# A change to a kernel

A Trainium2 kernel in raw Bass for eight cores. Each change is traced through the code before it is run; then its result is given, and at the end why.

## The inputs

From the reference program:

~~~python
kernel_name = 'mk_vit_tower_d1_tok_img1024_r4_29ede4'
~~~

The reference program's inputs, by name, type and shape, before any split over the cores:

~~~text
x: float32 [32, 3, 256, 256]
L0_tok_scharr: float32 [2, 1, 3, 3]
L0_attn_Wq: float32 [256, 1024]
L0_attn_Wk: float32 [256, 1024]
L0_attn_Wv: float32 [256, 1024]
L0_attn_W_pre_th: float32 [16, 16]
L0_attn_W_post_th: float32 [16, 16]
L0_attn_mem_k: float32 [16, 4, 64]
L0_attn_mem_v: float32 [16, 4, 64]
L0_attn_head_scale_params: float32 [1, 16, 1, 1]
L0_attn_Wg: float32 [256, 1024]
L0_attn_bg: float32 [1024]
L0_attn_Wo: float32 [1024, 256]
L0_ffn_w1: float32 [256, 1024]
L0_ffn_b1: float32 [1024]
L0_ffn_w2: float32 [1024, 256]
L0_ffn_b2: float32 [256]
~~~

## The kernel

This version passes the check below. Parts that the changes do not touch are left out, as marked.

~~~python
from contextlib import ExitStack
import concourse.bass as bass
from concourse import mybir
F32 = mybir.dt.float32
ALU = mybir.AluOpType
ACT = mybir.ActivationFunctionType
P = 128
GRAY = (0.2989, 0.587, 0.114)
LN_EPS = 1e-5
NORM_EPS = 1e-12
QK_SCALE = 10.0
TOPK = 64
MASKED = -1e30
AHEAD = 2
WARM_UP = 10
TAKEN = -3e38
FIRST_SCHEDULE = {
    0: (("cur", "softmax"), ("first", "first_k", 1, 0), ("first", "first_sum_q", 1), ("first", "first_k", 1, 1),
        ("first", "first_turn_q", 1)),
    1: (("cur", "softmax"), ("first", "first_sum_k", 1), ("first", "dots1", 0, 4), ("first", "first_turn_k", 1),
        ("first", "dots1", 4, 6)),
    2: (("cur", "softmax"), ("first", "dots1", 6, 16)),
# ... lines 23 to 40 left out
SCHEDULE = {
# ... lines 42 to 62 left out
LAST_SCHEDULE = {
# ... lines 64 to 82 left out
OWN_STEPS = ("own_values", "own_project", "own_norm", "own_xn_t", "own_b2", "own_up", "own_down")
FIRST_STEPS = (("first_edges", 0), ("first_moments", 0), ("first_norm", 0), ("first_edges", 1), ("first_xn_t", 0),
# ... lines 85 to 89 left out
    def __init__(self, eng):
        self.eng, self.seen = eng, {}
    def __call__(self, sem, events=1):
        self.seen[sem.name] = (sem, self.seen.get(sem.name, (sem, 0))[1] + events)
        return self.seen[sem.name][1]
    def peek(self, sem, events=1):
        return self.seen.get(sem.name, (sem, 0))[1] + events
    def settle(self, *only):
        for name in [s.name for s in only] or list(self.seen):
            if name in self.seen:
                sem, events = self.seen.pop(name)
                self.eng.sem_inc(sem, -events)
def vit_layer(nc, x, scharr, Wq, Wk, Wv, W_pre, W_post, mem_k, mem_v, head_scale, Wg, bg, Wo, w1, b1, w2, b2, out):
    B, C, N, D = x.shape
    H, MEM, DH = mem_k.shape
    HD = H * DH
    KT = D // P
    TT = N // P
    FT = HD // P
    WF = w1.shape[1] // P
    J = MEM + N
    R = P // H
    NB = N // R
    NP = NB // 2
    J0 = MEM + P
    I1 = P - R
    REST = J - 2 * P
    assert H * R == P and TT == 2 and KT == 2 and 2 * DH == P and WF == FT == 8 and 0 < REST <= R
    def cols(b):
        return MEM + R * (b + 1)
    ORDER = [p for n in range(NP // 2) for p in (NP - 1 - n, n)]
    LAST_ORDER = ORDER[:5] + [6, 4, 7, 2, 5, 3, 9, 11, 8, 10, 12]
    assert NP == 16 and sorted(LAST_ORDER) == sorted(ORDER)
    FIRST_ORDER = [2, 6, 4, 3, 0, 5, 1, 15, 13, 14, 11, 12, 9, 10, 8, 7]
    assert sorted(FIRST_ORDER) == sorted(ORDER) and FIRST_ORDER[-1] == ORDER[-1] and LAST_ORDER[:AHEAD + 2] == ORDER[:AHEAD + 2]
    def later(s, n, order):
        return ((s + n) % NP, order if s + n < NP else ORDER)
    def before(s, order):
        return (s - 1, order) if s else (NP - 1, ORDER)
    def new_tile(s, order):
        return all((p < NP // 2) != (order[s] < NP // 2) for p in order[:s])
    def score_parts(p):
        n = cols(2 * p + 1)
        return [(0, (0, 1), n)] if 2 * n <= 512 else [(0, (0,), n - R), (n - R, (1,), n)]
    def plan(b):
        n = cols(b)
        if n <= TOPK:
            return "all", 0, 0
        drop = n - TOPK
        low = drop // 8 + 1
        return ("low", low, drop % 8) if low < 8 else ("top", TOPK // 8, 7)
    with ExitStack() as ctx:
        def sb(name, shape):
            return ctx.enter_context(nc.sbuf_tensor(name, shape, F32))
        def sem(name):
            return ctx.enter_context(nc.semaphore(name))
# ... lines 146 to 154 left out
        pre_mix = sb("pre_mix", [P, P])
        post_mix = sb("post_mix", [P, P])
        table_warm = sb("table_warm", [P, 1])
        future = sb("future", [P, R])
# ... lines 159 to 178 left out
        by_row = sb("by_row", [P, 2, 2, J])
        scores = sb("scores", [P, 4, 2, J])
        probs = sb("probs", [P, 2, 2, J])
        work = sb("work", [P, 2, J])
        mix_n = sb("mix_n", [P, 2, 2, P])
        pt0 = sb("pt0", [P, H, N])
        pt1 = sb("pt1", [P, H, N - I1])
        heads_t = sb("heads_t", [P, FT, N])
        stats = sb("stats", [P, TT, 6])
        mv = sb("mv", [P, 2, TT, 2])
        rstd = sb("rstd", [P, 2, TT])
        shift = sb("shift", [P, 2, TT])
        root_q = sb("root_q", [P, TT, H])
        root_k = sb("root_k", [P, TT, H])
        k_rows = sb("k_rows", [P, N])
        top8 = sb("top8", [P, 2, 2, 8])
        cut8 = sb("cut8", [P, 2, 8])
        neg_max = sb("neg_max", [P, 2, 2])
        total = sb("total", [P, 2, 2])
        inv_total = sb("inv_total", [P, 2, 2])
        halo = edge_hi[32:32 + 3 * C, 0:TT * D].rearrange("p (t d) -> p t d", t=TT)
        halo_w = edge_lo[32:32 + 3 * C]
        halo_zone = edge_hi[32:64, 0:TT * D]
        warm = probs[:, 0].rearrange("p k j -> p (k j)")[:, 0:D]
        abs_v = wide[:, 0:2, :]
        squares = {"q": wide, "k": heads_t}
# ... lines 205 to 214 left out
        banks = [ctx.enter_context(nc.psum_tensor(f"bank{i}", [P, 512], F32)) for i in range(4)]
        score_ps = [ctx.enter_context(nc.psum_tensor(f"score_ps{i}", [P, 512], F32)) for i in range(2)]
        pt_ps = [ctx.enter_context(nc.psum_tensor(f"pt_ps{i}", [P, 512], F32)) for i in range(2)]
# ... lines 218 to 237 left out
        block_step = [sem(f"block_step{k}") for k in range(2)]
        max_step = [sem(f"max_step{k}") for k in range(2)]
        sum_step = sem("sum_step")
# ... lines 241 to 279 left out
        scores_ready = sem("scores_ready")
        scores_free = sem("scores_free")
        max_ready = sem("max_ready")
        exp_ready = sem("exp_ready")
        inv_ready = sem("inv_ready")
        mix_ready = sem("mix_ready")
# ... lines 286 to 288 left out
        ONE_BANK = ("project", "xn_t", "xn2_t", "sum_q", "sum_k", "turn_q", "turn_k", "k_rows", "own_project", "own_xn_t", "own_down")
        TWO_BANKS = ("first_edges", "own_values", "own_up")
        CHUNKS = ("values", "v", "gate", "edges", "q", "k", "dots1", "dots0", "ffn_up")
        HALF_BANK = ("first_q", "first_k")
        TILE_BANK = ("mem_k", "first_xn_t", "first_sum_q", "first_sum_k", "first_turn_q", "first_turn_k", "first_k_rows")
        def units(whose, step, *part):
            if step in ONE_BANK or step == "ffn_down" and part[0] == 0:
                return [step]
            if step in TWO_BANKS:
                return [f"{step}.{n}" if whose == "own" else f"{step}.{part[0]}.{n}" for n in range(2)]
            if step in TILE_BANK:
                return [f"{step}.{part[0]}"]
            if step in HALF_BANK:
                return [f"{step}.{part[0]}.{part[1]}"]
            return [f"{'first_' if whose == 'first' else ''}{step}.{n}" for n in range(*part)] if step in CHUNKS else []
        def rotate(steps, among=(0, 1, 2, 3)):
            names = [u for step in steps for u in units(*step)]
            return {u: among[n % len(among)] for n, u in enumerate(names)}
        def slots(schedule):
            return [step for s in range(NP) for step in schedule[s]]
        FILL = [("first", *step) for step in FIRST_STEPS]
        TAIL = [("own", step, 1) for step in OWN_STEPS]
        BANK = {}
        def bank(u):
            return banks[BANK[u]]
        def run(eng, settle, prologue, background, core, after=None):
            def steps(todo, i):
                for whose, step, *part in todo:
                    background(step, None if whose == "first" else i, *part)
            def batch(first, last, i):
                order, schedule = (FIRST_ORDER, FIRST_SCHEDULE) if first else (LAST_ORDER, LAST_SCHEDULE) if last else (ORDER, SCHEDULE)
                BANK.update(rotate(slots(schedule)))
                for s in range(NP):
                    core(s, order, first, last)
                    steps(schedule[s], i)
                settle()
# ... lines 325 to 336 left out
        def hurried(step, t):
            return step == "first_norm" or step == "own_norm" and t == TT - 1
        def load_halo(eng, image):
            for dx in range(3):
                lo, hi = max(0, 1 - dx), min(D, D + 1 - dx)
                eng.dma_start(halo[dx:dx + 3 * C - 2:3, :, lo:hi], image[:, P - 1:P + 1, lo + dx - 1:hi + dx - 1]
                              ).then_inc(halo_here, 16)
        @block.sync
        def _(sp):
            tally = Tally(sp)
            def prologue():
# ... lines 348 to 372 left out
                for dst, src in ((wg_sb, Wg), (w1_sb, w1)):
                    sp.dma_start(dst[:], src.rearrange("(k p) n -> p k n", p=P)).then_inc(loaded_pe, 16)
                sp.dma_start(w2_sb[:], w2.rearrange("(k p) n -> p k n", p=P)).then_inc(loaded_pe, 16)
            def regroup(s, order):
                r = s % 2
                p = order[s]
                if new_tile(s, order):
                    sp.wait_ge(dots_ready, tally(dots_ready))
                sp.wait_ge(by_row_free[r], tally(by_row_free[r]))
                n = cols(2 * p + 1)
                for k in range(2):
                    b = 2 * p + k
                    src = dots0 if b < NB // 2 else dots1
                    i0 = R * (b % (NB // 2))
                    sp.dma_start(by_row[:, r, k, 0:n], src[i0:i0 + R, :, 0:n]).then_inc(by_row_here[r], 16)
            def background(step, i, lo=0, hi=1):
                if step == "load_x":
                    sp.wait_ge(halo_free, tally(halo_free))
                    load_halo(sp, x[i + 1])
                if step == "own_down":
                    sp.wait_ge(out_ready, tally(out_ready))
                    sp.dma_start(out[i, P * lo:P * lo + P], h_new[:, lo]).then_inc(out_stored, 16)
                if step == "add_output":
                    sp.wait_ge(out_ready, tally(out_ready))
                    sp.dma_start(out[i - 1].rearrange("(t p) d -> p t d", p=P), out_sb[:]).then_inc(out_stored, 16)
            def core(s, order, first, last):
                if s is None:
                    for n in range(AHEAD + 2):
                        regroup(n, order)
                elif s + AHEAD + 2 < NP or not last:
                    regroup(*later(s, AHEAD + 2, order))
            run(sp, tally.settle, prologue, background, core)
        @block.gpsimd
        def _(pool):
            tally = Tally(pool)
            def chain(ins):
                ins.then_inc(pool_step, 1)
                pool.wait_ge(pool_step, tally(pool_step))
            def make_gray():
                pool.wait_ge(x_here, tally(x_here, 16))
                inner = gray[:, :, 1:D + 1]
                chain(pool.tensor_scalar(inner, x_in[:, 0], GRAY[0], 1.0, ALU.mult, ALU.mult))
                for c in (1, 2):
                    chain(pool.tensor_scalar(x_in[:, c], x_in[:, c], GRAY[c], 1.0, ALU.mult, ALU.mult))
                    chain(pool.tensor_tensor(inner, inner, x_in[:, c], ALU.add))
                pool.sem_inc(gray_ready, 1)
                pool.sem_inc(x_used, 1)
# ... lines 420 to 450 left out
            def constants():
# ... lines 452 to 467 left out
                for e in range(2):
                    chain(pool.tensor_scalar(dots0[mem, 0, DH * e:DH * e + DH], dots1[mem, 5 + e, 0:DH], total[mem, 0, 1:2], 1.0,
                                             ALU.mult, ALU.mult))
                pool.sem_inc(const_pe, 1)
                pool.sem_inc(const_act, 1)
            def normalise_prepare(w, t0=0, t1=TT):
                pool.wait_ge(mv_ready, tally(mv_ready, t1 - t0))
                rs, sh = rstd[:, w, t0:t1], shift[:, w, t0:t1]
                chain(pool.tensor_scalar(rs, mv[:, w, t0:t1, 1], LN_EPS, 1.0, ALU.add, ALU.mult))
                chain(pool.tensor_tensor(rs, rs, power[:].to_broadcast([P, t1 - t0]), ALU.pow))
                chain(pool.tensor_tensor(sh, mv[:, w, t0:t1, 0], rs, ALU.mult))
                chain(pool.tensor_scalar(sh, sh, -1.0, 1.0, ALU.mult, ALU.mult))
                pool.sem_inc(rstd_ready, 1)
            def inverse_root(norms):
                chain(pool.tensor_scalar(norms, norms, NORM_EPS * NORM_EPS, 1.0, ALU.max, ALU.mult))
                chain(pool.tensor_tensor(norms, norms, power[:].to_broadcast([P, H]), ALU.pow))
            def spread_root(t):
                inverse_root(root_k[:, t])
                chain(pool.tensor_scalar(k_spread[:, t].rearrange("p (r h) -> p r h", h=H),
                                         root_k[:, t].unsqueeze(1).to_broadcast([P, R, H]), 1.0, 1.0, ALU.mult, ALU.mult))
            def mask_future(s, order):
                pool.wait_ge(scores_copied, tally(scores_copied))
                for k in range(2):
                    n = cols(2 * order[s] + k)
                    own = scores[:, s % 4, k, n - R:n]
                    pool.tensor_tensor(own, own, future[:], ALU.add).then_inc(scores_ready, 1)
            def scale_rows(s, order):
                r = s % 2
                n = cols(2 * order[s] + 1)
                if s == 0 or order is FIRST_ORDER and new_tile(s, order):
                    pool.wait_ge(k_rows_ready, tally(k_rows_ready))
                pool.wait_ge(by_row_here[r], tally(by_row_here[r], 32))
                keys = by_row[:, r, :, MEM:n]
                ins = pool.tensor_tensor(keys, keys, k_rows[:, 0:n - MEM].unsqueeze(1).to_broadcast([P, 2, n - MEM]), ALU.mult)
                if s < NP - 1:
                    ins.then_inc(by_row_scaled[r], 1)
                    return
                chain(ins)
                pool.sem_inc(by_row_scaled[r], 1)
                pool.sem_inc(k_rows_free, 1)
            def core(s, order, first, last):
                if s is None:
                    scale_rows(0, order)
                    for n in range(AHEAD):
                        scale_rows(n + 1, order)
                        mask_future(n, order)
                    return
                if s + AHEAD < NP or not last:
                    mask_future(*later(s, AHEAD, order))
                if s + AHEAD + 1 < NP or not last:
                    scale_rows(*later(s, AHEAD + 1, order))
            def background(step, i, lo=0, hi=1):
                if hurried(step, lo):
                    pool.wait_ge(mv_ready, tally(mv_ready))
                    rs = rstd[:, 0, lo:lo + 1]
                    chain(pool.tensor_scalar(rs, mv[:, 0, lo, 1:2], LN_EPS, 1.0, ALU.add, ALU.mult))
                    chain(pool.tensor_tensor(rs, rs, power[:], ALU.pow))
                    pool.sem_inc(rstd_tile, 1)
                if step == "own_norm" and lo == 0:
                    normalise_prepare(0, lo, lo + 1)
                if step == "first_turn_q":
                    pool.wait_ge(sums_ready, tally(sums_ready))
                    inverse_root(root_q[:, lo])
                    pool.sem_inc(q_root_ready, 1)
                if step == "first_turn_k":
                    pool.wait_ge(sums_ready, tally(sums_ready))
                    spread_root(lo)
                    pool.sem_inc(k_root_ready, 1)
                if step == "scale_wo":
                    pool.wait_ge(loaded_wo, tally(loaded_wo, 16))
                    for f in range(FT):
                        chain(pool.tensor_scalar(wo_sb[:, f, :], wo_sb[:, f, :], head_scale_in[:, f:f + 1], 0.5, ALU.mult, ALU.mult))
                if step == "own_b2":
                    pool.wait_ge(xn2_done, tally(xn2_done))
                    chain(pool.tensor_tensor(h_new[:, lo], h_new[:, lo], b2_sb[:], ALU.add))
                    pool.sem_inc(own_mid_ready, 1)
                if step == "norm2":
                    normalise_prepare(1)
                if step == "move_h":
                    pool.wait_ge(h_mid_free, tally(h_mid_free))
                    chain(pool.tensor_copy(h_mid[:], h_cur[:]))
                    pool.sem_inc(h_moved, 1)
                if step == "keep_h":
                    chain(pool.tensor_copy(h_cur[:], h_new[:]))
                    pool.sem_inc(h_kept, 1)
                if step == "gray":
                    make_gray()
                if step == "add_b2":
                    pool.wait_ge(xn2_done, tally(xn2_done))
                    for t in range(TT):
                        chain(pool.tensor_tensor(h_mid[:, t], h_mid[:, t], b2_sb[:], ALU.add))
                    pool.sem_inc(h_mid_ready, 1)
                if step == "edges" and hi == 2:
                    pool.wait_ge(abs_ready, tally(abs_ready))
                    chain(pool.tensor_tensor(h_new[:], h_new[:], abs_v, ALU.add))
                    pool.sem_inc(h_ready, 1)
                if step == "norm1":
                    normalise_prepare(0)
                if step == "root_k":
                    if lo == 0:
                        pool.wait_ge(sums_ready, tally(sums_ready))
                    for t in range(lo, hi):
                        spread_root(t)
                    if hi == TT:
                        pool.sem_inc(k_root_ready, 1)
                if step == "root_q":
                    if lo == 1:
                        pool.wait_ge(sums_ready, tally(sums_ready))
                    inverse_root(root_q[:, lo])
                    pool.sem_inc(q_root_ready, 1)
            run(pool, tally.settle, prologue, background, core)
        @block.tensor
        def _(pe):
            tally = Tally(pe)
            holder = {}
            def take_bank(u):
                holder[BANK[u]] = u
                pe.wait_ge(bank_free[BANK[u]], tally(bank_free[BANK[u]]))
                return bank(u)
            def copied(u):
                if holder[BANK[u]] == u:
                    pe.wait_ge(bank_free[BANK[u]], tally.peek(bank_free[BANK[u]]))
            def prologue():
                for k in range(2):
                    pe.sem_inc(score_free[k], 1)
                    pe.sem_inc(pt_free[k], 1)
                for i in range(4):
                    pe.sem_inc(bank_free[i], 1)
                pe.wait_ge(warm_ready, tally(warm_ready))
                for n in range(WARM_UP):
                    pe.matmul(score_ps[0][:, 0:D], warm[:, 0:P], warm, start=True, stop=True)
            def constants():
                pe.wait_ge(const_pe, tally(const_pe))
                ps = take_bank("mem_k.0")
                pe.transpose(ps[:, H * MEM:H * MEM + 2 * FT], bias_in, ident[0:2 * FT, 0:2 * FT])
                pe.transpose(ps[:, 0:H * MEM], dots0[0:H * MEM, 0, 0:P], ident[0:H * MEM, 0:H * MEM]
                             ).then_inc(pe_act[BANK["mem_k.0"]], 1)
            def score_products(s, order):
                r = s % 2
                p = order[s]
                pe.wait_ge(by_row_scaled[r], tally(by_row_scaled[r]))
                pe.wait_ge(score_free[r], tally(score_free[r]))
                for at, ks, n in score_parts(p):
                    mm = pe.matmul(score_ps[r][:, at:at + len(ks) * n], pre_mix[:], by_row[:, r, ks[0]:ks[-1] + 1, 0:n],
                                   start=True, stop=True)
                mm.then_inc(score_full[r], 1)
            def post_products(s, order):
                for k in range(2):
                    b = 2 * order[s] + k
                    n = cols(b)
                    pe.wait_ge(mix_ready, tally(mix_ready))
                    pe.wait_ge(pt_free[k], tally(pt_free[k]))
                    tiles = [(j, min(j + P, n)) for j in range(0, n, P)]
                    for t, (j0, j1) in enumerate(tiles):
                        last_mm = pe.matmul(pt_ps[k][0:j1 - j0, P * t:P * t + P], probs[:, s % 2, k, j0:j1], mix_n[:, s % 2, k, :],
                                            start=True, stop=True)
                    last_mm.then_inc(pt_full[k], 1)
            def core(s, order, first, last):
                if s is None:
                    for n in range(AHEAD):
                        score_products(n, order)
                    return
                if not (s == 0 and first):
                    post_products(*before(s, order))
                if s + AHEAD < NP or not last:
                    score_products(*later(s, AHEAD, order))
# ... lines 634 to 648 left out
            def project():
                for g in range(FT // 2):
                    copied(f"values.{g}")
                ps = take_bank("project")
                for t in range(TT):
                    for f in range(FT):
                        mm = pe.matmul(ps[:, D * t:D * t + D], heads_t[:, f, P * t:P * t + P], wo_sb[:, f, :],
                                       start=(f == 0), stop=(f == FT - 1))
                mm.then_inc(pe_dve[BANK["project"]], 1)
            def features(name, w, src, lo, hi):
                for u in range(lo, hi):
                    ps = take_bank(f"{name}.{u}")
                    for e in range(2):
                        f = 2 * u + e
                        for c in range(KT):
                            mm = pe.matmul(ps[:, N * e:N * e + N], w[:, c, P * f:P * f + P], src[:, c],
                                           start=(c == 0), stop=(c == KT - 1))
                    mm.then_inc(pe_act[BANK[f"{name}.{u}"]], 1)
            def sums_of_squares(u, of, t0, t1):
                ps = take_bank(u)
                toks = slice(P * t0, P * t1)
                for half in range(2):
                    sel = head_sel[:, 2 - 2 * half:34 - 2 * half]
                    for g in range(4):
                        mm = pe.matmul(ps[32 * g:32 * g + 32, toks], sel, squares[of][:, 4 * half + g, toks],
                                       start=(half == 0), stop=(half == 1))
                mm.then_inc(pe_act[BANK[u]], 1)
            def turn_sums(u, of, t0, t1):
                pe.wait_ge(sum_rows_ready, tally(sum_rows_ready))
                ps = take_bank(u)
                for t in range(t0, t1):
                    mm = pe.transpose(ps[:, P * t:P * t + P], sum_rows[of][:, P * t:P * t + P], ident[:])
                mm.then_inc(pe_act[BANK[u]], 1)
            def transposes(u, dst_act):
                ps = take_bank(u)
                for c in range(KT):
                    for t in range(TT):
                        mm = pe.transpose(ps[:, N * c + P * t:N * c + P * t + P], xn[:, t, P * c:P * c + P], ident[:])
                mm.then_inc(dst_act[BANK[u]], 1)
            def dots(name, t, heads, n):
                ps = take_bank(name)
                for at, h in enumerate(heads):
                    rows = slice(DH * (h % 2), DH * (h % 2) + DH)
                    mm = pe.matmul(ps[:, n * at:n * at + n], q_t[rows, h // 2, P * t:P * t + P], k_t[rows, h // 2, 0:n],
                                   start=True, stop=True)
                mm.then_inc(pe_act[BANK[name]], 1)
            def own_values(t):
# ... lines 696 to 702 left out
                for n in range(2):
# ... lines 704 to 712 left out
                    mm.then_inc(pe_dve[BANK[u]], 1)
            def own_product(u, src, w, t, before_it):
                ps = take_bank(u)
                for f in range(FT):
                    if f % (FT // 2) == 0:
                        copied(f"{before_it}.{2 * f // FT}")
                    mm = pe.matmul(ps[:, 0:D], src[:, f, P * t:P * t + P], w[:, f, :], start=(f == 0), stop=(f == FT - 1))
                mm.then_inc(pe_dve[BANK[u]], 1)
            def background(step, i, lo=0, hi=1):
# ... lines 722 to 821 left out
                if step == "first_edges":
                    pe.wait_ge(gray_ready, tally(gray_ready))
                    for k in range(2):
# ... lines 825 to 830 left out
                        if lo == 0 and k == 0:
                            pe.wait_ge(halo_w_ready, tally(halo_w_ready))
                            pe.wait_ge(halo_here, tally(halo_here, 16 * 3))
                        pe.matmul(ps[:, 0:D], halo_w[:, k, lo, :], halo[:, 1 - lo, :], start=False, stop=True).then_inc(pe_act[BANK[u]], 1)
                if step in ("first_q", "first_k"):
                    if lo == hi == 0:
# ... lines 837 to 870 left out
        def _(act):
            tally = Tally(act)
            at = {}
            def full(u):
                act.wait_ge(pe_act[BANK[u]], tally(pe_act[BANK[u]]))
                return bank(u)
            def both(ins, u, ready):
                ins.then_inc(act_step, 1)
                act.wait_ge(act_step, tally(act_step))
                act.sem_inc(bank_free[BANK[u]], 1)
                act.sem_inc(ready, 1)
            def free(ins, u):
                ins.then_inc(bank_free[BANK[u]], 1)
            def halves(ps):
                return ps[:].rearrange("p (e n) -> p e n", e=2)
            def prologue():
                act.sem_inc(scores_free, 4)
                act.sem_inc(out_stored, 16)
                for t in range(TT):
                    act.dma_start(x_in[:, :, t], x[0, :, P * t:P * t + P].rearrange("c p d -> p c d")).then_inc(first_x_here[t], 16)
                act.dma_start(wq_sb[:], Wq.rearrange("(k p) n -> p k n", p=P)).then_inc(loaded_wq, 16)
                act.dma_start(wk_sb[:], Wk.rearrange("(k p) n -> p k n", p=P)).then_inc(loaded_wk, 16)
                act.wait_ge(table_ready, tally(table_ready))
                act.activation(table_warm[:], table_warm[:], ACT.Exp)
            def constants():
                act.wait_ge(const_act, tally(const_act))
                ps = full("mem_k.0")
                act.mul(half_bg[:], ps[:, H * MEM:H * MEM + FT], 0.5)
                act.copy(b1_sb[:], ps[:, H * MEM + FT:H * MEM + 2 * FT])
                for e in range(2):
                    rows = slice(DH * e, DH * e + DH)
                    src = ps[rows, 0:H * MEM].rearrange("p (f e m) -> p f e m", e=2, m=MEM)[:, :, e, :]
                    ins = act.copy(k_t[rows, :, 0:MEM], src)
                free(ins, "mem_k.0")
            def copy_scores(s, order):
                act.wait_ge(scores_free, tally(scores_free))
                r = s % 2
                act.wait_ge(score_full[r], tally(score_full[r]))
                for at, ks, n in score_parts(order[s]):
                    ins = act.copy(scores[:, s % 4, ks[0]:ks[-1] + 1, 0:n],
                                   score_ps[r][:, at:at + len(ks) * n].rearrange("p (k n) -> p k n", n=n))
                ins.then_inc(act_step, 1)
                act.wait_ge(act_step, tally(act_step))
                act.sem_inc(score_free[r], 1)
                act.sem_inc(scores_copied, 1)
                act.sem_inc(by_row_free[r], 1)
            def exponentials(s, order):
                act.wait_ge(max_ready, tally(max_ready))
                for k in range(2):
                    b = 2 * order[s] + k
                    n = cols(b)
                    kind = plan(b)[0]
                    act.activation(probs[:, s % 2, k, 0:n], scores[:, s % 4, k, 0:n], ACT.Exp,
                                   bias=neg_max[:, s % 2, k:k + 1], scale=-1.0 if kind == "low" else 1.0,
                                   accum_out=total[:, s % 2, k:k + 1] if kind == "all" else None).then_inc(exp_ready, 1)
            def normalise_mix(s, order):
                act.wait_ge(inv_ready, tally(inv_ready))
                for k in range(2):
                    act.mul(mix_n[:, s % 2, k, :], post_mix[:], inv_total[:, s % 2, k:k + 1]).then_inc(mix_ready, 1)
            def copy_probs(s, order):
                for k in range(2):
                    b = 2 * order[s] + k
                    n = cols(b)
                    act.wait_ge(pt_full[k], tally(pt_full[k]))
                    for t, j0 in enumerate(range(0, n, P)):
                        m = min(P, n - j0)
                        src = pt_ps[k][0:m, P * t:P * t + P].rearrange("p (r h) -> p h r", h=H)
                        dst = (pt0[0:m, :, R * b:R * b + R], pt1[0:m, :, R * b - I1:R * b - I1 + R] if b >= NB // 2 - 1 else None,
                               pt_rest)[t]
                        ins = act.copy(dst, src)
                    ins.then_inc(pt_free[k], 1)
            def core(s, order, first, last):
                if s is None:
                    for n in range(AHEAD):
                        copy_scores(n, order)
                    exponentials(0, order)
                    return
                if not (s == 0 and first):
                    copy_probs(*before(s, order))
# ... lines 950 to 952 left out
                if s == NP - 1:
                    tally.settle(*pt_full)
            def normalise(w, src):
                act.wait_ge(rstd_ready, tally(rstd_ready))
                for t in range(TT):
                    act.activation(xn[:, t], src[:, t], ACT.Identity, bias=shift[:, w, t:t + 1], scale=rstd[:, w, t:t + 1]
                                   ).then_inc(xn_ready, 1)
            def background(step, i, lo=0, hi=1):
# ... lines 961 to 984 left out
                if step in ("first_sum_q", "first_sum_k"):
                    u = f"{step}.{lo}"
                    toks = slice(P * lo, P * lo + P)
                    both(act.copy(sum_rows[step[-1]][:, toks], full(u)[:, toks]), u, sum_rows_ready)
                if step in ("first_turn_q", "first_turn_k"):
                    u = f"{step}.{lo}"
                    src = full(u)[:, P * lo:P * lo + P].rearrange("p (g m) -> p g m", g=4)[:, :, 0:4]
                    both(act.copy(roots[step[-1]][:, lo].rearrange("p (a g e) -> p g a e", a=2, g=4),
                                  src.rearrange("p g (a e) -> p g a e", a=2)), u, sums_ready)
                if step == "first_k_rows":
                    u = f"{step}.{lo}"
                    both(act.copy(k_rows[:, P * lo:P * lo + P], full(u)[:, 0:P]), u, k_rows_ready)
                if step == "own_xn_t":
                    ps = full(step)
                    both(act.copy(xn_t[:, :, P * lo:P * lo + P], ps[:, 0:KT * P].rearrange("p (c n) -> p c n", c=KT)), step, xn2_done)
                if step == "own_up":
                    u = "own_up.0"
                    ps = full(u)
                    for f in range(WF // 2):
                        ins = act.activation(q_t[:, f, P * lo:P * lo + P], ps[:, P * f:P * f + P], ACT.Relu, bias=b1_sb[:, f:f + 1])
                    free(ins, u)
                if step == "load_x":
                    act.wait_ge(x_used, tally(x_used))
                    act.dma_start(x_in[:], x[i + 1].rearrange("c (t p) d -> p c t d", p=P)).then_inc(x_here, 16)
                if step == "softmax":
                    normalise_mix(at["slot"], at["order"])
                    if at["more"]:
                        exponentials(*later(at["slot"], 1, at["order"]))
                if step in ("dots1", "dots0") and lo == 0:
                    act.wait_ge(q_root_ready, tally(q_root_ready))
                if step == "dots1":
                    for h in range(lo, hi):
                        u = f"first_dots1.{h}" if i is None else f"dots1.{h}"
                        ps = full(u)
                        ins = act.mul(dots1[:, h, :], ps[:, 0:J], root_q[:, 1, h:h + 1])
                        both(ins, u, dots_ready) if h == H - 1 else free(ins, u)
                if step == "dots0":
                    for n in range(lo, hi):
                        u = f"first_dots0.{n}" if i is None else f"dots0.{n}"
                        ps = full(u)
                        h = 4 * (n // 2) + n % 2
                        for e in range(2):
                            ins = act.mul(dots0[:, h + 2 * e, :], ps[:, J0 * e:J0 * e + J0], root_q[:, 0, h + 2 * e:h + 2 * e + 1])
                        both(ins, u, dots_ready) if n == 7 else free(ins, u)
                if step == "k_rows":
                    ps = full(step)
                    act.wait_ge(k_rows_free, tally(k_rows_free))
                    both(act.copy(k_rows[:], ps[:, 0:N]), step, k_rows_ready)
                if step == "v":
                    for n in range(lo, hi):
# ... lines 1035 to 1109 left out
        def _(dve):
            tally = Tally(dve)
            def full(u):
                dve.wait_ge(pe_dve[BANK[u]], tally(pe_dve[BANK[u]]))
                return bank(u)
            def make_first_gray(t):
                dve.wait_ge(first_x_here[t], tally(first_x_here[t], 16))
                inner = gray[:, t, 1:D + 1]
                dve.tensor_scalar(inner, x_in[:, 0, t], GRAY[0], None, ALU.mult).then_inc(dve_step, 1)
                for c in (1, 2):
                    dve.wait_ge(dve_step, tally(dve_step))
                    dve.scalar_tensor_tensor(out=inner, in0=x_in[:, c, t], scalar=GRAY[c], in1=inner, op0=ALU.mult, op1=ALU.add
                                             ).then_inc(dve_step, 1)
                dve.wait_ge(dve_step, tally(dve_step))
                dve.sem_inc(gray_ready, 1)
# ... lines 1125 to 1149 left out
            def memory_norms():
                dve.wait_ge(const_dve, tally(const_dve))
                mem = slice(0, H * MEM)
                dve.scalar_tensor_tensor(out=dots0[mem, 1, 0:DH], in0=dots1[mem, 5, 0:DH], scalar=1.0,
                                         in1=dots1[mem, 5, 0:DH], op0=ALU.mult, op1=ALU.mult,
                                         accum_out=total[mem, 0, 0:1]).then_inc(mv_ready, 1)
            def views(s, order):
                p = order[s]
                return ([plan(2 * p + k) for k in range(2)],
                        [scores[:, s % 4, k, 0:cols(2 * p + k)] for k in range(2)],
                        [work[:, k, 0:cols(2 * p + k)] for k in range(2)])
            def find_max(s, order):
                dve.wait_ge(scores_ready, tally(scores_ready, 2))
                for k, src in enumerate(views(s, order)[1]):
                    dve.max(top8[:, s % 2, k, :], src).then_inc(max_step[k], 1)
            def give_max(s, order):
                plans, src, _ = views(s, order)
                for k in range(2):
                    dve.wait_ge(max_step[k], tally(max_step[k]))
                    if plans[k][0] == "low":
                        dve.tensor_scalar(src[k], src[k], -1.0, None, ALU.mult).then_inc(max_step[k], 1)
                for k in range(2):
                    if plans[k][0] == "low":
                        dve.wait_ge(max_step[k], tally(max_step[k]))
                dve.tensor_scalar(neg_max[:, s % 2, :], top8[:, s % 2, :, 0], -1.0, None, ALU.mult).then_inc(max_ready, 1)
            def start_cut(s, order):
                plans, src, wrk = views(s, order)
                for k in range(2):
                    if plans[k][0] == "low":
                        dve.max(cut8[:, k, :], src[k]).then_inc(block_step[k], 1)
                    elif plans[k][0] == "top":
                        dve.match_replace(wrk[k], top8[:, s % 2, k, :], src[k], TAKEN).then_inc(block_step[k], 1)
            def find_cut(s, order):
                plans, src, wrk = views(s, order)
                for r in range(1, 8):
                    for k in range(2):
                        if r < plans[k][1] and not (r == 1 and plans[k][0] == "top"):
                            dve.wait_ge(block_step[k], tally(block_step[k]))
                            dve.match_replace(wrk[k], cut8[:, k, :], src[k] if r == 1 else wrk[k], TAKEN
                                              ).then_inc(block_step[k], 1)
                    for k in range(2):
                        if r < plans[k][1]:
                            dve.wait_ge(block_step[k], tally(block_step[k]))
                            dve.max(cut8[:, k, :], wrk[k]).then_inc(block_step[k], 1)
            def cut_and_sum(s, order):
                p = order[s]
                dve.wait_ge(exp_ready, tally(exp_ready, 2))
                for k in range(2):
                    kind, rounds, at = plan(2 * p + k)
                    n = cols(2 * p + k)
                    if kind == "all":
                        continue
                    dve.wait_ge(block_step[k], tally(block_step[k]))
                    pr = probs[:, s % 2, k, 0:n]
                    dve.scalar_tensor_tensor(out=pr, in0=scores[:, s % 4, k, 0:n], scalar=cut8[:, k, at:at + 1], in1=pr,
                                             op0=ALU.is_ge if kind == "top" else ALU.is_le, op1=ALU.mult,
                                             accum_out=total[:, s % 2, k:k + 1]).then_inc(sum_step, 1)
            def give_inverse(s, order):
                summed = [k for k in range(2) if plan(2 * order[s] + k)[0] != "all"]
                if summed:
                    dve.wait_ge(sum_step, tally(sum_step, len(summed)))
                dve.reciprocal(inv_total[:, s % 2, :], total[:, s % 2, :]).then_inc(inv_ready, 1)
                dve.sem_inc(scores_free, 1)
            def core(s, order, first, last):
                new = (0, order) if s is None else later(s, 1, order)
                more = s is None or s + 1 < NP or not last
                if more:
                    find_max(*new)
                if s is not None:
                    cut_and_sum(s, order)
                if more:
                    give_max(*new)
                    start_cut(*new)
                if s is not None:
                    give_inverse(s, order)
                if more:
                    find_cut(*new)
            def moments(w, src):
                for t in range(TT):
                    dve.bn_stats(stats[:, t, :], src[:, t]).then_inc(dve_step, 1)
                for t in range(TT):
                    dve.wait_ge(dve_step, tally(dve_step))
                    dve.bn_aggr(mv[:, w, t, :], stats[:, t, :]).then_inc(mv_ready, 1)
            def gate_heads(lo, hi):
                for g in range(lo, hi):
                    u = f"values.{g}"
                    ps = full(u)
                    fs = slice(2 * g, 2 * g + 2)
                    if g == 0:
                        dve.wait_ge(gates_ready, tally(gates_ready))
                    dve.scalar_tensor_tensor(out=heads_t[:, fs, :], in0=gate_t[:, fs, :], scalar=1.0,
                                             in1=ps[:].rearrange("p (f n) -> p f n", n=N), op0=ALU.add, op1=ALU.mult
                                             ).then_inc(bank_free[BANK[u]], 1)
            def background(step, i, lo=0, hi=1):
# ... lines 1244 to 1258 left out
                if step == "own_project":
                    ps = full(step)
                    if lo == 0:
                        dve.wait_ge(h_kept, tally(h_kept))
                    dve.tensor_tensor(h_new[:, lo], h_cur[:, lo], ps[:, 0:D], ALU.add).then_inc(dve_step, 1)
                    dve.wait_ge(dve_step, tally(dve_step))
                    dve.sem_inc(bank_free[BANK[step]], 1)
# ... lines 1266 to 1275 left out
                if step == "own_down":
                    ps = full(step)
                    dve.wait_ge(own_mid_ready, tally(own_mid_ready))
                    dve.tensor_tensor(h_new[:, lo], h_new[:, lo], ps[:, 0:D], ALU.add).then_inc(dve_step, 1)
                    dve.wait_ge(dve_step, tally(dve_step))
                    dve.sem_inc(bank_free[BANK[step]], 1)
# ... lines 1282 to 1284 left out
                if step == "add_project":
                    ps = full("project")
                    dve.wait_ge(h_moved, tally(h_moved))
                    dve.tensor_tensor(h_mid[:], h_mid[:], ps[:].rearrange("p (t d) -> p t d", t=TT), ALU.add).then_inc(dve_step, 1)
                    dve.wait_ge(dve_step, tally(dve_step))
                    dve.sem_inc(bank_free[BANK["project"]], 1)
# ... lines 1291 to 1294 left out
                if step == "first_moments":
                    dve.wait_ge(abs_ready, tally(abs_ready))
                    dve.tensor_tensor(h_new[:, lo], h_new[:, lo], h_mid[:, lo], ALU.add).then_inc(dve_step, 1)
                    dve.wait_ge(dve_step, tally(dve_step))
                    dve.bn_stats(stats[:, lo, :], h_new[:, lo]).then_inc(dve_step, 1)
# ... lines 1300 to 1314 left out
CORES = 8
_INS = ["x", "L0_tok_scharr", "L0_attn_Wq", "L0_attn_Wk", "L0_attn_Wv", "L0_attn_W_pre_th", "L0_attn_W_post_th", "L0_attn_mem_k",
        "L0_attn_mem_v", "L0_attn_head_scale_params", "L0_attn_Wg", "L0_attn_bg", "L0_attn_Wo", "L0_ffn_w1", "L0_ffn_b1",
        "L0_ffn_w2", "L0_ffn_b2"]
def kernel(**inputs):
# ... lines 1320 to 1324 left out
    images, _, rows, width = inputs["x"].shape
# ... lines 1326 to 1328 left out
    for name in _INS:
        a = _np.asarray(inputs[name])
        if name in ("L0_attn_W_pre_th", "L0_attn_W_post_th"):
            a = _np.tile(a.T, (P // a.shape[0], 1))
# ... lines 1333 to 1335 left out
        args.append(nc.dram_tensor(f"in_{name}_dram", shape, _mybir.dt.from_np(a.dtype), kind="ExternalInput").ap())
    out = nc.dram_tensor("out_dram", (share, rows, width), _mybir.dt.float32, kind="ExternalOutput").ap()
# ... lines 1338 to 1343 left out
~~~

## The check

Each version is built for the chip and then run in the instruction-level simulator with its race detector on. The run must end, and the outputs must be finite and agree with the reference within bounds. A version can fail by a data race, a semaphore race, a deadlock, NaN or inf, wrong values, a read of memory that it has not written, or a refusal by the build. The simulator fills memory that was never written with NaN and refuses most reads of bytes that still belong to an earlier tile.

## Change 1, to the kernel above

~~~diff
--- before.py
+++ after.py
@@ -4,6 +4,7 @@
 F32 = mybir.dt.float32
 ALU = mybir.AluOpType
 ACT = mybir.ActivationFunctionType
+AXIS = mybir.AxisListType
 P = 128
 GRAY = (0.2989, 0.587, 0.114)
 LN_EPS = 1e-5
@@ -131,6 +132,8 @@
     def score_parts(p):
         n = cols(2 * p + 1)
         return [(0, (0, 1), n)] if 2 * n <= 512 else [(0, (0,), n - R), (n - R, (1,), n)]
+    def negated(p):
+        return any(plan(2 * p + k)[0] == "low" for k in range(2))
     def plan(b):
         n = cols(b)
         if n <= TOPK:
@@ -192,7 +195,7 @@
         root_k = sb("root_k", [P, TT, H])
         k_rows = sb("k_rows", [P, N])
         top8 = sb("top8", [P, 2, 2, 8])
-        cut8 = sb("cut8", [P, 2, 8])
+        cut8 = sb("cut8", [P, 2, 2, 8])
         neg_max = sb("neg_max", [P, 2, 2])
         total = sb("total", [P, 2, 2])
         inv_total = sb("inv_total", [P, 2, 2])
@@ -490,7 +493,12 @@
                 for k in range(2):
                     n = cols(2 * order[s] + k)
                     own = scores[:, s % 4, k, n - R:n]
-                    pool.tensor_tensor(own, own, future[:], ALU.add).then_inc(scores_ready, 1)
+                    pool.tensor_tensor(own, own, future[:], ALU.subtract if negated(order[s]) else ALU.add).then_inc(scores_ready, 1)
+            def normalise_mix(s):
+                pool.wait_ge(inv_ready, tally(inv_ready))
+                for k in range(2):
+                    pool.tensor_scalar(mix_n[:, s % 2, k, :], post_mix[:], inv_total[:, s % 2, k:k + 1], 1.0, ALU.mult, ALU.mult
+                                       ).then_inc(mix_ready, 1)
             def scale_rows(s, order):
                 r = s % 2
                 n = cols(2 * order[s] + 1)
@@ -516,6 +524,7 @@
                     mask_future(*later(s, AHEAD, order))
                 if s + AHEAD + 1 < NP or not last:
                     scale_rows(*later(s, AHEAD + 1, order))
+                normalise_mix(s)
             def background(step, i, lo=0, hi=1):
                 if hurried(step, lo):
                     pool.wait_ge(mv_ready, tally(mv_ready))
@@ -907,26 +916,23 @@
                 r = s % 2
                 act.wait_ge(score_full[r], tally(score_full[r]))
                 for at, ks, n in score_parts(order[s]):
-                    ins = act.copy(scores[:, s % 4, ks[0]:ks[-1] + 1, 0:n],
-                                   score_ps[r][:, at:at + len(ks) * n].rearrange("p (k n) -> p k n", n=n))
+                    ins = act.mul(scores[:, s % 4, ks[0]:ks[-1] + 1, 0:n],
+                                  score_ps[r][:, at:at + len(ks) * n].rearrange("p (k n) -> p k n", n=n),
+                                  -1.0 if negated(order[s]) else 1.0)
                 ins.then_inc(act_step, 1)
                 act.wait_ge(act_step, tally(act_step))
                 act.sem_inc(score_free[r], 1)
                 act.sem_inc(scores_copied, 1)
                 act.sem_inc(by_row_free[r], 1)
             def exponentials(s, order):
-                act.wait_ge(max_ready, tally(max_ready))
+                act.wait_ge(max_ready, tally(max_ready, 1 if plan(2 * order[s])[0] == "top" else 2))
                 for k in range(2):
                     b = 2 * order[s] + k
                     n = cols(b)
                     kind = plan(b)[0]
                     act.activation(probs[:, s % 2, k, 0:n], scores[:, s % 4, k, 0:n], ACT.Exp,
-                                   bias=neg_max[:, s % 2, k:k + 1], scale=-1.0 if kind == "low" else 1.0,
+                                   bias=neg_max[:, s % 2, k:k + 1], scale=-1.0 if negated(order[s]) else 1.0,
                                    accum_out=total[:, s % 2, k:k + 1] if kind == "all" else None).then_inc(exp_ready, 1)
-            def normalise_mix(s, order):
-                act.wait_ge(inv_ready, tally(inv_ready))
-                for k in range(2):
-                    act.mul(mix_n[:, s % 2, k, :], post_mix[:], inv_total[:, s % 2, k:k + 1]).then_inc(mix_ready, 1)
             def copy_probs(s, order):
                 for k in range(2):
                     b = 2 * order[s] + k
@@ -1007,7 +1013,6 @@
                     act.wait_ge(x_used, tally(x_used))
                     act.dma_start(x_in[:], x[i + 1].rearrange("c (t p) d -> p c t d", p=P)).then_inc(x_here, 16)
                 if step == "softmax":
-                    normalise_mix(at["slot"], at["order"])
                     if at["more"]:
                         exponentials(*later(at["slot"], 1, at["order"]))
                 if step in ("dots1", "dots0") and lo == 0:
@@ -1159,24 +1164,25 @@
                         [scores[:, s % 4, k, 0:cols(2 * p + k)] for k in range(2)],
                         [work[:, k, 0:cols(2 * p + k)] for k in range(2)])
             def find_max(s, order):
+                plans, src, _ = views(s, order)
                 dve.wait_ge(scores_ready, tally(scores_ready, 2))
-                for k, src in enumerate(views(s, order)[1]):
-                    dve.max(top8[:, s % 2, k, :], src).then_inc(max_step[k], 1)
+                for k in range(2):
+                    if plans[k][0] == "top":
+                        dve.max(top8[:, s % 2, k, :], src[k]).then_inc(max_step[k], 1)
+                    elif negated(order[s]):
+                        dve.tensor_reduce(neg_max[:, s % 2, k:k + 1], src[k], AXIS.X, ALU.min).then_inc(max_ready, 1)
+                    else:
+                        dve.tensor_reduce(neg_max[:, s % 2, k:k + 1], src[k], AXIS.X, ALU.max, negate=True).then_inc(max_ready, 1)
             def give_max(s, order):
-                plans, src, _ = views(s, order)
-                for k in range(2):
-                    dve.wait_ge(max_step[k], tally(max_step[k]))
-                    if plans[k][0] == "low":
-                        dve.tensor_scalar(src[k], src[k], -1.0, None, ALU.mult).then_inc(max_step[k], 1)
-                for k in range(2):
-                    if plans[k][0] == "low":
+                if views(s, order)[0][0][0] == "top":
+                    for k in range(2):
                         dve.wait_ge(max_step[k], tally(max_step[k]))
-                dve.tensor_scalar(neg_max[:, s % 2, :], top8[:, s % 2, :, 0], -1.0, None, ALU.mult).then_inc(max_ready, 1)
+                    dve.tensor_scalar(neg_max[:, s % 2, :], top8[:, s % 2, :, 0], -1.0, None, ALU.mult).then_inc(max_ready, 1)
             def start_cut(s, order):
                 plans, src, wrk = views(s, order)
                 for k in range(2):
                     if plans[k][0] == "low":
-                        dve.max(cut8[:, k, :], src[k]).then_inc(block_step[k], 1)
+                        dve.max(cut8[:, s % 2, k, :], src[k]).then_inc(block_step[k], 1)
                     elif plans[k][0] == "top":
                         dve.match_replace(wrk[k], top8[:, s % 2, k, :], src[k], TAKEN).then_inc(block_step[k], 1)
             def find_cut(s, order):
@@ -1185,12 +1191,12 @@
                     for k in range(2):
                         if r < plans[k][1] and not (r == 1 and plans[k][0] == "top"):
                             dve.wait_ge(block_step[k], tally(block_step[k]))
-                            dve.match_replace(wrk[k], cut8[:, k, :], src[k] if r == 1 else wrk[k], TAKEN
+                            dve.match_replace(wrk[k], cut8[:, s % 2, k, :], src[k] if r == 1 else wrk[k], TAKEN
                                               ).then_inc(block_step[k], 1)
                     for k in range(2):
                         if r < plans[k][1]:
                             dve.wait_ge(block_step[k], tally(block_step[k]))
-                            dve.max(cut8[:, k, :], wrk[k]).then_inc(block_step[k], 1)
+                            dve.max(cut8[:, s % 2, k, :], wrk[k]).then_inc(block_step[k], 1)
             def cut_and_sum(s, order):
                 p = order[s]
                 dve.wait_ge(exp_ready, tally(exp_ready, 2))
@@ -1201,7 +1207,7 @@
                         continue
                     dve.wait_ge(block_step[k], tally(block_step[k]))
                     pr = probs[:, s % 2, k, 0:n]
-                    dve.scalar_tensor_tensor(out=pr, in0=scores[:, s % 4, k, 0:n], scalar=cut8[:, k, at:at + 1], in1=pr,
+                    dve.scalar_tensor_tensor(out=pr, in0=scores[:, s % 4, k, 0:n], scalar=cut8[:, s % 2, k, at:at + 1], in1=pr,
                                              op0=ALU.is_ge if kind == "top" else ALU.is_le, op1=ALU.mult,
                                              accum_out=total[:, s % 2, k:k + 1]).then_inc(sum_step, 1)
             def give_inverse(s, order):
~~~

### Trace

1. The hunks, in order.
- `AXIS` is a new alias of `mybir.AxisListType`.
- `negated(p)` is true when either block of pair p has a "low" plan.
- `cut8` becomes [P, 2, 2, 8], indexed by `s % 2`.
- Pool `mask_future` subtracts `future` for negated pairs.
- Pool gains `normalise_mix(s)` at the end of `core`: it reads `post_mix` and `inv_total`, writes `mix_n`, waits `inv_ready` and increments `mix_ready`.
- Act `copy_scores` multiplies by -1.0 or 1.0.
- `exponentials` waits for 1 or 2 `max_ready` and takes its scale from `negated`.
- Act loses `normalise_mix` and its `inv_ready` wait.
- DVE `find_max` uses `tensor_reduce` into `neg_max` for "all" and "low"; `give_max` acts only on "top".
- `start_cut`, `find_cut` and `cut_and_sum` index `cut8` by parity.

2. Shapes. `2 * DH == P` gives DH = 64 and FT = 8 gives H = 16, so R = 8, NB = 32, NP = 16. The split scores of pair 15 need (n-8)+n columns with n = MEM+256. That must fit 512, so MEM ≤ 4.

3. Can a pair mix "top" with something else? `exponentials` and `give_max` test only block 2p. `cols(b)` = MEM+8(b+1). "all" needs n ≤ 64, so b ≤ 6. "low" needs drop < 56, that is n < 120: 112+MEM ≤ 116 at b = 13 qualifies, and b = 14 has at least 121. Pairs 0-2 are all/all, pair 3 is all/low, pairs 4-6 low/low, pairs 7-15 top/top. No pair mixes "top", so counts 1 and 2 match the increments.

4. Values for pair 3, k = 0 ("all", negated). Scores hold -x. The mask gives -x minus `future`, the same value as the negation of x plus `future`. `ALU.min` gives -max(x) in `neg_max`. Exp of -1·(-x) + neg_max is exp(x - max). `accum_out` is kept because the kind is "all". For k = 1, `cut8` takes the largest of -x and `is_le` compares -x as before. Pairs 0-2 take the max with `negate=True`, also -max. Multiplying by 1.0 changes nothing for the others.

5. Operands. `post_mix`, `mix_n` and `inv_total` are SBUF, so Pool may touch them; a [P,1] scalar on Pool already occurs with `head_scale_in[:, f:f + 1]`. A free-axis reduce on VectorE is legal. Whether the builder takes `tensor_reduce(out, in, axis, op, negate=)` in this order is not shown by any printed line. `negated` calls `plan` only later, when it is bound.

6. Is `neg_max` overwritten too early now that `find_max(s+2)` writes it before `cut_and_sum(s+1)`? Its reader of that parity is exp(s). DVE passed `dve.wait_ge(exp_ready, tally(exp_ready, 2))` for s in core(s), so both reads are over. The max of top pairs is still written in `give_max`, after both `max_step` waits.

7. `max_ready` for slot s+1 may now arrive before `cut_and_sum(s)`. Exp(s+1) writes `probs[(s+1)%2]`. Its previous users are PE post(s-1) and DVE's in-place product of s-1. Act's core(s) ran `copy_probs(s-1)`, which waits `pt_full` of both blocks, and post(s-1) waited `mix_ready`, hence Pool, hence `inv_ready(s-1)`, after the `sum_step` wait. That orders `probs`, and `total` of the same parity as well: the reciprocal had completed. In slot 0 of the first batch, exp(1) meets no earlier parity-1 slot.

8. `mix_n[s%2]` moved to Pool: can it overwrite data PE post(s-2) still reads? Pool waits `inv_ready(s)`; DVE gave it after `exp_ready(s)`; Act issued exp(s) in slot s-1 after `copy_probs(s-2)` waited both `pt_full`. Example s = 2: copy_probs(0) in Act core(1), exp(2), DVE core(2), Pool write. `inv_total` overwritten by slot s+2 follows the same loop through `mix_ready(s)`. Parity carries across batches because NP = 16.

9. Is `mix_ready` taken singly safe? PE waits count 1 for k = 0. Each Q7 core finishes its share of k = 0 before starting k = 1, and, as the Trainium skill's GPSIMD page states, completion needs all eight cores, so the first increment belongs to k = 0. The two writes touch different bytes.

10. Who writes `post_mix` before Pool's read? Its load and wait are among left-out lines. The removed Act `normalise_mix` held no wait of its own for it, so its order reached Act from elsewhere. Pool passes `scores_copied` of slot 2 in `mask_future` before `normalise_mix(0)`, which follows Act's copies in core(0), and `inv_ready(0)` follows exp(0). What Act knew by copy_scores(2) therefore reaches Pool. Only a wait in the unprinted lines of Act's `core` after that copy could escape.

11. Deadlock. Pool core(s) blocks on `inv_ready(s)`. DVE core(s) needs `scores_ready(s+1)` (Pool slot s-1), exp(s) (Act slot s-1) and its own earlier background. Pool background of slot s comes after, but DVE's `core(s)` precedes its own background of slot s. PE core(s) needs only `mix_ready(s-1)`, and copy_scores(s+2) needs give_inverse(s-2). Prologue order is partly hidden; the printed edges form no cycle.

12. `scores`: "low" is no longer rewritten in place, so exp and the cut only read. Reuse waits for `scores_free`, after the sum and `exp_ready`. For "all", the reduce precedes exp through `max_ready`. `cut8` of one parity is reused two slots later, after the `sum_step` wait.

13. Settling. `inv_ready` is now decremented by Pool, its only waiter. `pt_full` is settled by Act in core(15). Post(15) formerly followed that through Act's mix; now it follows only copy_probs(14) on printed lines. Could the increment overtake the decrement harmfully? Additions commute, and Act's next `pt_full` wait follows its own decrement, so the value is exact. PE's batch-end decrement of `mix_ready` likewise stands unordered against mix(15) in the earlier code. Whether PE's hidden steps restore the order is not visible.

14. Weighing. No certain fault was found. The riskiest new access is Pool's `mix_n` write, closed by `act.wait_ge(pt_full[k], tally(pt_full[k]))` through exp and `inv_ready`. Residual doubts are the `post_mix` load, the `pt_full` settle and the `tensor_reduce` signature. The forecast is a pass.

Verdict before the run: it passes the check (chance of passing: 77 in 100).

### Result

The version passed the check. It also gave the right result on a Trainium2 chip.

## Why change 1 passed

A near version failed with a data race:

~~~text
RaceCondition: Single-core race (core 0)
WRITE(cut8) without proper synchronization with prior op READ(cut8) which is DVE instruction #67, but this WRITE is only synchronized with DVE instructions through #64.
[cut]
~~~

From that version to this one:

~~~diff
--- before.py
+++ after.py
@@ -196,5 +196,5 @@
         k_rows = sb("k_rows", [P, N])
         top8 = sb("top8", [P, 2, 2, 8])
-        cut8 = sb("cut8", [P, 2, 8])
+        cut8 = sb("cut8", [P, 2, 2, 8])
         neg_max = sb("neg_max", [P, 2, 2])
         total = sb("total", [P, 2, 2])
@@ -1183,5 +1183,5 @@
                 for k in range(2):
                     if plans[k][0] == "low":
-                        dve.max(cut8[:, k, :], src[k]).then_inc(block_step[k], 1)
+                        dve.max(cut8[:, s % 2, k, :], src[k]).then_inc(block_step[k], 1)
                     elif plans[k][0] == "top":
                         dve.match_replace(wrk[k], top8[:, s % 2, k, :], src[k], TAKEN).then_inc(block_step[k], 1)
@@ -1192,10 +1192,10 @@
                         if r < plans[k][1] and not (r == 1 and plans[k][0] == "top"):
                             dve.wait_ge(block_step[k], tally(block_step[k]))
-                            dve.match_replace(wrk[k], cut8[:, k, :], src[k] if r == 1 else wrk[k], TAKEN
+                            dve.match_replace(wrk[k], cut8[:, s % 2, k, :], src[k] if r == 1 else wrk[k], TAKEN
                                               ).then_inc(block_step[k], 1)
                     for k in range(2):
                         if r < plans[k][1]:
                             dve.wait_ge(block_step[k], tally(block_step[k]))
-                            dve.max(cut8[:, k, :], wrk[k]).then_inc(block_step[k], 1)
+                            dve.max(cut8[:, s % 2, k, :], wrk[k]).then_inc(block_step[k], 1)
             def cut_and_sum(s, order):
                 p = order[s]
@@ -1208,5 +1208,5 @@
                     dve.wait_ge(block_step[k], tally(block_step[k]))
                     pr = probs[:, s % 2, k, 0:n]
-                    dve.scalar_tensor_tensor(out=pr, in0=scores[:, s % 4, k, 0:n], scalar=cut8[:, k, at:at + 1], in1=pr,
+                    dve.scalar_tensor_tensor(out=pr, in0=scores[:, s % 4, k, 0:n], scalar=cut8[:, s % 2, k, at:at + 1], in1=pr,
                                              op0=ALU.is_ge if kind == "top" else ALU.is_le, op1=ALU.mult,
                                              accum_out=total[:, s % 2, k:k + 1]).then_inc(sum_step, 1)
~~~

The tightest place is `cut8` inside DVE `core`: `cut_and_sum(s, order)` reads the threshold as `scalar=cut8[:, s % 2, k, at:at + 1]`, and `start_cut(*new)` then issues `dve.max(cut8[:, s % 2, k, :], src[k])` for the next slot if that is "low". The `sum_step` wait comes only later, in `give_inverse`.

Before the change one shared `cut8` was safe there. `give_max` issued the "low" negation after `cut_and_sum` and waited on its `max_step`, so the earlier reads on the same queue were covered. The change removes that negation and its wait.

The near version kept one `cut8`. Its message gives the rule: a WRITE(cut8) must be synchronized with the prior READ(cut8), instruction #67, but was synchronized only through #64. The message does not name the operations, but in the printed code the only write of `cut8` with no wait after an earlier read is the `dve.max` of `start_cut`, against the `scalar_tensor_tensor` of `cut_and_sum`.

With `cut8 = sb("cut8", [P, 2, 2, 8])` the next slot writes the other half. The same half returns two slots later, after `dve.wait_ge(sum_step, tally(sum_step, len(summed)))` has covered its reads. For a "top" slot, `cut8` is written only in `find_cut`, also after that wait.

The trace in hindsight. The forecast was right. Step 12 decided it: "`cut8` of one parity is reused two slots later, after the `sum_step` wait" is the actual protection. The trace did not list the lost `max_step` wait that made the parity necessary, and step 14 named `mix_n` as the riskiest access instead.

One statement is too narrow as written: step 11 says that PE `core(s)` "needs only `mix_ready(s-1)`", but `post_products` also waits for `pt_free`, and `score_products` for `by_row_scaled` and `score_free`. No other false step was found.

The result settles the `tensor_reduce` argument order doubted in step 5. It also shows that no race was reported for the `post_mix` load of step 10 or the `pt_full` settle of step 13. Both rested on left-out lines, as did step 10's placing of the slot 2 copy in Act's core(0) and part of step 11's deadlock argument. The chip run gave the right values.

To carry over. When a change removes an in-place pass together with its semaphore wait, check which earlier reads on the same engine that wait also covered, and whether each buffer rewritten next has its own slot or a later wait before reuse.
